# A change to a kernel

A Trainium2 kernel in raw Bass. Each change is traced through the code before it is run; then its result is given, and at the end why.

## The inputs

From the reference program:

~~~python
kernel_name = 'mk_flamingo_gated_d2_seqx_r8_961d6b'
~~~

The reference program's inputs, by name, type and shape:

~~~text
x: float32 [16, 128, 128]
ctx_768: float32 [16, 128, 96]
mask_BxS2_bf1: bool [16, 128]
g_xattn: float32 [2]
g_ffn: float32 [2]
L0_xattn_Wv: float32 [64, 128]
L0_xattn_bv: float32 [64]
L0_xattn_Wt: float32 [64, 96]
L0_xattn_bt: float32 [64]
L0_ffn_w_gate: float32 [512, 128]
L0_ffn_w_up: float32 [512, 128]
L0_ffn_w_down: float32 [128, 512]
L1_xattn_g_norm: float32 [128]
L1_xattn_null_kv: float32 [2, 64]
L1_xattn_Wq: float32 [128, 1024]
L1_xattn_Wkv: float32 [96, 2048]
L1_xattn_Wout: float32 [1024, 128]
L1_xattn_g_out: float32 [128]
L1_ffn_clip_x: float32 [1]
L1_ffn_clip_down: float32 [1]
L1_ffn_w_gate: float32 [352, 128]
L1_ffn_w_up: float32 [352, 128]
L1_ffn_w_down: float32 [128, 352]
~~~

## The kernel

This version passes the check below. Parts that the changes do not touch are left out, as marked.

~~~python
from contextlib import ExitStack
import concourse.bass as bass
from concourse import mybir
ALU = mybir.AluOpType
ACT = mybir.ActivationFunctionType
AX_X = mybir.AxisListType.X
AX_XY = mybir.AxisListType.XY
F32 = mybir.dt.float32
F32R = mybir.dt.float32r
BF16 = mybir.dt.bfloat16
U8 = mybir.dt.uint8
MAGIC = 12582912.0
LN_EPS = 1e-5
COS_EPS = 1e-8
SCALE_FLOOR = 1e-5
QMAX = 127.0
class Signal:
    def __init__(self, sem, per=0, start=0):
        self.sem, self.per, self.start = sem, per, start
    def at(self, k, turn=0):
        return turn * self.per + (k + self.start)
def flamingo_kernel(nc, x, ctx_in, mask, g_xattn, g_ffn, wv0, bv0, wt0, bt0, wg0, wu0, wd0, g_norm, null_kv,
                    wq, wkv, wout, g_out, clip_x, clip_down, wg1, wu1, wd1, out):
    B, S, D = x.shape
    CD = ctx_in.shape[2]
    H0 = wv0.shape[0]
    I0 = wg0.shape[0]
    INNER = wq.shape[1]
    DH = null_kv.shape[1]
    NH = INNER // DH
    I1 = wg1.shape[0]
    P = 128
    assert S == P and D == P and 2 * DH == P
    G = 4
    NG = B // G
    T = G * S
    C0 = I0 // P
    NCH = INNER // P
    HPU = 4
    UPT = 2 * NH // HPU
    NPAIR = B // 2
    VW = DH + 1
    CHUNKS1 = [(0, 128), (128, 128), (256, I1 - 256)]
    NC1 = len(CHUNKS1)
    SMALL_LOADS = 8
    W1_LOADS = 5
    SETUP_V = 18
    ATT_SCALE = float(DH) ** -0.5
    es = ExitStack()
    with es:
        def sb(name, shape, dt=F32):
            return es.enter_context(nc.sbuf_tensor(name, shape, dt))
        def signal(name, per=0, start=None):
            if start is None:
                start = 1 if per else 0
            return Signal(es.enter_context(nc.semaphore(name)), per, start)
        psum = es.enter_context(nc.psum_tensor("psum", [P, 8, 512], F32))
        bank = [psum[:, n, :] for n in range(8)]
        gu_bank = [(bank[5], bank[6]), (bank[4], bank[2])]
        X = sb("X", [P, B, D])
        KT = sb("KT", [P, NCH, B * S])
        V = sb("V", [P, B, NH, VW])
# ... lines 63 to 70 left out
        nw = sb("nw", [NH, D])
        wgT1 = sb("wgT1", [P, I1], BF16)
        wuT1 = sb("wuT1", [P, I1], BF16)
        wdT1 = sb("wdT1", [P, NC1, D], BF16)
        gout_bc = sb("gout_bc", [P, D])
# ... lines 76 to 84 left out
            def __init__(self, name, cols, dt=F32):
                self.t, self.cols, self.at = sb(name, [P, cols], dt), cols, 0
            def carve(self, cols, start=None, dt=None):
                self.at = self.at if start is None else start
                a = self.t[:, self.at:self.at + cols]
                self.at += cols
                assert self.at <= self.cols, (self.at, self.cols)
                return a if dt is None else a.bitcast(dt)
# ... lines 93 to 97 left out
        work = Region("work", 7700 + INNER)
        wgT0 = work.carve(I0 // 2, 0, BF16)
        wuT0 = work.carve(I0 // 2, None, BF16)
        wdT0 = work.carve(I0 // 2, None, BF16).rearrange("p (c d) -> p c d", c=C0)
        t_sb = work.carve(T)
# ... lines 103 to 108 left out
        FREE_EARLY = 7700 - NCH * 2 * S - 4 * 2 * S - 4
# ... lines 110 to 132 left out
        def stage(cols):
            room = B * S - T
            assert cols <= room
            if kat[0] % room + cols > room:
                kat[0] += room - kat[0] % room
            c, at = divmod(kat[0], room)
            kat[0] += cols
            return KT[:, c, T + at:T + at + cols]
        wkv_f = []
        w0 = []
        for _ in range(2):
# ... lines 144 to 153 left out
        gates = stage(6)
        w1 = [stage(NC1 * P) for _ in range(2)] + [stage(I1)]
        go_f = stage(D)
        u1 = [stage(NC1 * P) for _ in range(2)] + [stage(I1)]
        nvb = stage(NCH * NH).rearrange("p (c h) -> p c h", c=NCH)
        mask_f = stage(S)[0:B, :]
        mask_u8 = stage(S // 4)[0:B, :].bitcast(U8)
        XN = KT[:, 0, :].rearrange("p (b d) -> p b d", b=B)
# ... lines 162 to 260 left out
        NKV = NCH + 2 * G
# ... lines 262 to 268 left out
        mn_done = sig("mn_done", UPT)
        null_sub = sig("null_sub", UPT)
        sim_sub = sig("sim_sub", UPT)
# ... lines 272 to 307 left out
        def bcast(col, n):
            k = col.shape[1]
            return col.rearrange("p (k o) -> p k o", o=1).to_broadcast([P, k, n])
        def has(lag, k, first, tail):
            return k < lag if tail else (k >= lag or not first)
        def run_c(eng, step):
            for k in range(UPT):
                step(0, k, first=True)
            with eng.Fori(1, NPAIR - 1) as i:
                for k in range(UPT):
                    step(i, k)
            for k in range(UPT):
                step(NPAIR - 1, k, last=True)
            for k in range(UPT):
                step(NPAIR, k, tail=True)
        def run_d(eng, step):
            step(0, None)
            with eng.Fori(1, NG) as i:
                step(i, i - 1)
            step(None, NG - 1)
        def run_a(eng, step):
            step(0, None)
            with eng.Fori(1, NG) as i:
                step(i, i - 1)
            step(None, NG - 1)
        def settle(eng):
            eng.sem_inc(waits_met.sem, 1)
        block = es.enter_context(nc.Block())
        @block.sync
        def _(sp):
            def load(dst, src, signal_):
                sp.dma_start(dst, src).then_inc(signal_.sem, 16)
# ... lines 340 to 364 left out
            for n, w in enumerate((wg1, wu1)):
                load(w1[n][:, 0:2 * P].rearrange("p (c d) -> p c d", c=2), w[0:2 * P, :].rearrange("(c p) d -> p c d", p=P),
                     ld_w1)
                load(w1[n][0:I1 - 2 * P, 2 * P:3 * P], w[2 * P:I1, :], ld_w1)
            load(w1[2], wd1, ld_w1)
            wo_v = wout.rearrange("(c p) d -> p c d", p=P)
# ... lines 371 to 380 left out
            def keys(turn, hg):
                slot = 2 * (hg % 2)
                sp.dma_start(kTs[:, slot:slot + 2, :],
                             KT[:, 2 * hg:2 * hg + 2, bass.ds(turn * (2 * S), 2 * S)]).then_inc(k_copied[hg].sem, 16)
# ... lines 385 to 418 left out
            def rsqrt(src, mid_buf, dst, scale, eps, n, mid, done, k_mid, turn):
                settle(pool)
                pool.tensor_scalar(mid_buf, src, scale, eps, ALU.mult, ALU.add).then_inc(mid.sem, 1)
                pool.wait_ge(mid.sem, mid.at(k_mid, turn))
                pool.tensor_tensor(dst, mid_buf, half[:, 0:n], ALU.pow).then_inc(done.sem, 1)
            def prepare_weights():
                pool.wait_ge(ld_small.sem, ld_small.at(16 * SMALL_LOADS))
                pool.wait_ge(setup_p.sem, setup_p.at(2))
                pool.tensor_scalar(nvb, nvb, nv_col, None, ALU.mult).then_inc(setup_p.sem, 1)
                pool.wait_ge(ld_wq.sem, ld_wq.at(32))
                pool.tensor_tensor(prod.rearrange("p (h e) -> p h e", h=NH), wq_f.rearrange("p (h e) -> p h e", h=NH),
                                   nk_bc.rearrange("p (o e) -> p o e", o=1).to_broadcast([P, NH, DH]),
                                   ALU.mult).then_inc(setup_p.sem, 1)
                pool.wait_ge(setup_v.sem, setup_v.at(3))
                pool.tensor_copy(V[:, :, :, DH:VW].rearrange("p b h o -> p b (h o)"), bcast(mcol[:, :], NH)).then_inc(setup_p.sem, 1)
            def split_x(turn, pair):
                pool.wait_ge(q_done.sem, q_done.at(0 if turn is None else 4, 0 if turn is None else turn))
                src = xT[:, bass.ds(pair * (2 * S), 2 * S)]
                pool.tensor_copy(xs_hi, src).then_inc(xs_hi_ready.sem, 1)
                pool.wait_ge(xs_hi_ready.sem, xs_hi_ready.at(1 if turn is None else 2, 0 if turn is None else turn))
                settle(pool)
                pool.tensor_tensor(xs_lo, src, xs_hi.bitcast(F32), ALU.subtract).then_inc(xs_ready.sem, 1)
# ... lines 441 to 514 left out
        def _(act):
# ... lines 516 to 527 left out
            def split_wkv(n):
                rows = CD + 1 - n
                act.wait_ge(ld_wkv.sem, ld_wkv.at(16 * 3))
                act.activation(wkv_hi[0:rows, n * INNER:(n + 1) * INNER], wkv_f[n][0:rows, :], ACT.Copy).then_inc(wkv_hi_done.sem, 1)
            def gate_functions():
                act.wait_ge(ld_small.sem, ld_small.at(16 * SMALL_LOADS))
                act.activation(tg[:, 0:4], gates[:, 0:4], ACT.Tanh).then_inc(setup_a.sem, 1)
                act.activation(ex, gates[:, 4:6], ACT.Exp, scale=-1.0).then_inc(setup_a.sem, 1)
            def ternary_out():
                for n, w in enumerate((wgT0, wuT0, wdT0)):
                    act.wait_ge(setup_t.sem, setup_t.at(4 + n))
                    dst = w if n < 2 else w.rearrange("p c d -> p (c d)")
                    act.activation(dst, bank[4 + n], ACT.Identity, bias=-MAGIC).then_inc(setup_a.sem, 1)
            def int8_out():
                for n, w in enumerate((wgT1, wuT1)):
                    act.wait_ge(setup_t.sem, setup_t.at(7 + n))
                    act.activation(w[:, :], bank[4 + n][:, 0:I1], ACT.Identity, bias=-MAGIC).then_inc(setup_a.sem, 1)
                act.wait_ge(setup_t.sem, setup_t.at(9))
                for c, (a, m) in enumerate(CHUNKS1):
                    ins = act.activation(wdT1[0:m, c, :], bank[6][0:m, c * P:(c + 1) * P], ACT.Identity, bias=-MAGIC)
                ins.then_inc(setup_a.sem, 1)
            def kv_evac(i, j):
                act.wait_ge(kv_done.sem, kv_done.at(j + 1, i))
                src = bank[(1, 7)[j % 2]]
                if j < NCH:
                    act.activation(KT[:, j, bass.ds(i * T, T)], src, ACT.Copy).then_inc(kv_out.sem, 1)
                else:
                    b, hf = (j - NCH) // 2, (j - NCH) % 2
                    n = NH // 2
                    dst = V[:, bass.ds(i * G + b, 1), n * hf:n * hf + n, 0:DH].rearrange("p o h e -> p (o h) e")
                    act.activation(dst, src.rearrange("p (h e) -> p h e", h=n), ACT.Copy).then_inc(kv_out.sem, 1)
            def q_evac(count, turn, hg, src):
                act.wait_ge(q_done.sem, q_done.at(count, turn))
                act.activation(qT[:, 2 * hg:2 * hg + 2, :], src.rearrange("p (c t) -> p c t", c=2),
                               ACT.Copy).then_inc(q_out.sem, 1)
            def silu(f, b):
                act.wait_ge(gu_done.sem, gu_done.at(b + 1, f))
                if b == 0:
                    act.wait_ge(htr_done.sem, htr_done.at(0, f))
                act.activation(hbuf[:, b, :], gu_bank[b % 2][0], ACT.Silu, scale=dqg[:, b:b + 1]).then_inc(silu_done.sem, 1)
            def h_quantised(f, b):
                act.wait_ge(htr_done.sem, htr_done.at(b + 1, f))
                if b >= 2:
                    act.wait_ge(down_done.sem, down_done.at(b - 1, f))
                elif b == 0:
                    act.wait_ge(down_done.sem, down_done.at(0, f))
                act.activation(hqT[b % 2].rearrange("p c t -> p (c t)"), bank[5 + b % 2], ACT.Identity,
                               bias=-MAGIC).then_inc(hqT_ready.sem, 1)
# ... lines 576 to 610 left out
                    kv_evac(s, 0)
                    act.wait_ge(v_ready.sem, v_ready.at(1, s))
                    act.wait_ge(norm2_done.sem, norm2_done.at(1, s))
                    act.activation(sq[0:H0, :], v_sb[0:H0, :], ACT.Square).then_inc(sqv_ready.sem, 1)
                if ffn:
                    silu(f, 3)
                else:
                    gate_functions()
                    ternary_out()
                if att:
                    for j in range(1, 5):
                        kv_evac(s, j)
                else:
                    q_evac(1, 0, 0, bank[0])
                    q_evac(2, 0, 1, bank[1])
                if ffn:
                    h_quantised(f, 0)
                    h_quantised(f, 1)
                if att:
                    kv_evac(s, 5)
                if ffn:
                    h_quantised(f, 2)
                if att:
                    kv_evac(s, 6)
                    if not ffn:
                        int8_out()
                if ffn:
                    h_quantised(f, 3)
                if not att:
                    q_evac(3, 0, 2, bank[0])
                    q_evac(4, 0, 3, bank[1])
                if att:
                    for j in range(7, 14):
                        kv_evac(s, j)
                if att:
                    act.wait_ge(xtr_done.sem, xtr_done.at(2, s))
                    act.activation(xqT, bank[3], ACT.Identity, bias=-MAGIC).then_inc(xqT_ready.sem, 1)
                    kv_evac(s, 14)
                    silu(s, 0)
                if ffn:
                    act.wait_ge(xtr3_done.sem, xtr3_done.at(1, f))
                    act.activation(xTs, bank[3], ACT.Identity, scale=gn_col[:, 0:1]).then_inc(xTs_ready.sem, 1)
                if att:
                    kv_evac(s, 15)
                if ffn:
                    act.wait_ge(null_done.sem, null_done.at(1, f))
                    act.activation(null_logit[:, bass.ds(f * G, G), :].rearrange("p b h -> p (b h)"),
                                   bank[2][:, 0:G * NH], ACT.Copy).then_inc(null_ready.sem, 1)
                    act.wait_ge(xTs_ready.sem, xTs_ready.at(1, f))
                    act.activation(xT[:, bass.ds(f * T, T)], xTs, ACT.Copy).then_inc(xT_ready.sem, 1)
                if not ffn:
                    act.wait_ge(setup_v.sem, setup_v.at(SETUP_V))
                    act.wait_ge(setup_t.sem, setup_t.at(11))
                    act.wait_ge(setup_p.sem, setup_p.at(5))
            run_a(act, a_step)
            act.activation(table_out[:, :], tg[:, 0:1], ACT.Exp)
            def c_step(turn, k, first=False, last=False, tail=False):
                if has(3, k, first, tail):
                    m = (k - 3) % UPT
                    act.wait_ge(ot_done.sem, ot_done.at(k - 2, turn))
                    if not first or k >= 5:
                        act.wait_ge(wo_done.sem, wo_done.at(k - 4, turn))
                    act.activation(oTs[m % 2], bank[6][:, 0:2 * S], ACT.Copy).then_inc(ot_out.sem, 1)
                if k == 3 and not first:
                    act.wait_ge(pnt_done.sem, pnt_done.at(0, turn))
                    act.activation(pnT, bank[6][0:NH, 0:2 * S], ACT.Copy).then_inc(pnt_out.sem, 1)
                if has(1, k, first, tail):
                    m = (k - 1) % UPT
                    act.wait_ge(pt_done.sem, pt_done.at(k, turn))
                    if not first or k >= 3:
                        act.wait_ge(pv_done.sem, pv_done.at(k - 2, turn))
                    act.activation(PTs[m % 2], bank[4], ACT.Copy).then_inc(pt_out.sem, 1)
                if not tail:
                    act.wait_ge(sim_sub.sem, sim_sub.at(k + 1, turn))
                    act.wait_ge(null_sub.sem, null_sub.at(k + 1, turn))
                    act.activation(Sx[k % 4], Sx[k % 4], ACT.Exp, scale=ATT_SCALE).then_inc(exp_done.sem, 1)
                if k % 2 == 1 and not last and not tail:
                    q_evac(4 + k // 2 + 1, turn, k // 2, bank[6])
                if k == 3 and not first:
                    act.wait_ge(y_done.sem, y_done.at(0, turn))
                    act.wait_ge(x3_done.sem, x3_done.at(-1, turn))
                    act.activation(yS.rearrange("p b d -> p (b d)"), bank[7][:, 0:2 * D], ACT.Copy).then_inc(y_out.sem, 1)
            run_c(act, c_step)
            def d_step(s, f):
                if f is not None:
                    act.activation(table_out[:, :], sx[:, 0:1], ACT.Silu)
                    for c, (a, m) in enumerate(CHUNKS1):
                        act.wait_ge(d_gu.sem, d_gu.at(c + 1, f))
                        if c != 1:
                            act.wait_ge(d_h.sem, d_h.at(max(c - 1, 0), f))
                        act.activation(sg1[c % 2][0:m, :], bank[1 + 2 * c][0:m, :], ACT.Silu,
                                       scale=dq1[0:m, 0, c:c + 1]).then_inc(d_silu.sem, 1)
                if s is not None:
                    act.wait_ge(d_tr.sem, d_tr.at(1, s))
                    act.wait_ge(d_gu.sem, d_gu.at(0, s))
                    act.activation(xq1, bank[0], ACT.Identity, bias=-MAGIC).then_inc(d_xq.sem, 1)
            act.wait_ge(gmax_v.sem, gmax_v.at(5))
            run_d(act, d_step)
            act.wait_ge(gmax_v.sem, gmax_v.at(9))
            with act.Fori(0, NG // 2) as i:
                for p in range(2):
                    act.wait_ge(e_hq.sem, e_hq.at(p - 1, i))
                    for c0, c1, m in ((0, 2, P), (2, 3, CHUNKS1[2][1])):
                        ins = act.activation(uh[p][0:m, c0:c1, :], Hh[0:m, c0:c1, bass.ds(i * (2 * T) + p * T, T)],
                                             ACT.Identity, bias=MAGIC, scale=sx[0:m, 3:4])
                    ins.then_inc(e_u.sem, 1)
        @block.tensor
        def _(pe):
            for s in (ctx_tr, tT_done, norm2_done, bc_done, xtr_done, xtr3_done, vT_done, dots_done, gu_done, htr_done,
                      down_done, null_done, kv_done, q_done, sim_done, pt_done, pv_done,
                      ot_done, wo_done, pnt_done, y_done, d_tr, d_gu, e_down):
                pe.sem_inc(s.sem, s.start)
            def transpose(dst, src):
                m = src.shape[0]
                return pe.transpose(dst, src, ident[0:m, 0:m])
            def product3(dst, a_hi, a_lo, b_hi, b_lo):
                pe.matmul(dst, a_hi, b_hi, start=True, stop=False)
                pe.matmul(dst, a_hi, b_lo, start=False, stop=False)
                return pe.matmul(dst, a_lo, b_hi, start=False, stop=True)
            pe.wait_ge(ident_ready.sem, ident_ready.at(1))
            pe.wait_ge(ld_l0.sem, ld_l0.at(32))
            pe.wait_ge(setup_v.sem, setup_v.at(2))
            transpose(bank[1][:, 0:B], mask_f).then_inc(setup_t.sem, 1)
            transpose(bank[3][:, 0:H0], wL0[0:H0, :])
            transpose(bank[3][0:CD, H0:2 * H0], wT0[0:H0, :]).then_inc(setup_t.sem, 1)
            def weight_sums():
                pe.wait_ge(setup_v.sem, setup_v.at(4))
                pe.matmul(bank[4][:, 0:3], ones[:, :], ms0[:, 0:3], start=True, stop=True).then_inc(setup_t.sem, 1)
            def ternary_transposes():
                pe.wait_ge(setup_v.sem, setup_v.at(8))
                for n in range(3):
                    for c in range(C0):
                        ins = transpose(bank[4 + n][:, c * P:(c + 1) * P], w0[n][:, c * P:(c + 1) * P])
                    ins.then_inc(setup_t.sem, 1)
            def int8_transposes():
                pe.wait_ge(setup_v.sem, setup_v.at(16))
                for n in range(2):
                    pe.wait_ge(setup_a.sem, setup_a.at(4 + n))
                    for c, (a, m) in enumerate(CHUNKS1):
                        ins = transpose(bank[4 + n][:, a:a + m], u1[n][0:m, c * P:(c + 1) * P])
                    ins.then_inc(setup_t.sem, 1)
                pe.wait_ge(setup_a.sem, setup_a.at(6))
                for c, (a, m) in enumerate(CHUNKS1):
                    ins = transpose(bank[6][0:m, c * P:(c + 1) * P], u1[2][:, a:a + m])
                ins.then_inc(setup_t.sem, 1)
            def null_values_out():
                pe.wait_ge(setup_p.sem, setup_p.at(3))
                pe.wait_ge(ld_wo.sem, ld_wo.at(16))
                pe.wait_ge(setup_a.sem, setup_a.at(7))
                for c in range(NCH):
                    ins = pe.matmul(bank[4][0:NH, 0:D], nvb[:, c, :], wo_f[:, c, :], start=(c == 0), stop=(c == NCH - 1))
                ins.then_inc(setup_t.sem, 1)
                pe.wait_ge(setup_a.sem, setup_a.at(8))
                pe.matmul(bank[5][:, 0:D], rs1[:, 0, 6:7].to_broadcast([P, P]), ident[:, :], start=True,
                          stop=True).then_inc(setup_t.sem, 1)
            def kv(i, j):
                pe.wait_ge(kv_out.sem, kv_out.at(max(j - 1, 0), i))
                dst = bank[(1, 7)[j % 2]]
                if j < NCH:
                    w = slice(j * P, (j + 1) * P)
                    ins = product3(dst, wkv_hi[0:CD + 1, w], wkv_lo[0:CD + 1, w], ca_hi[0:CD + 1, :], ca_lo[0:CD + 1, :])
                else:
                    b, hf = (j - NCH) // 2, (j - NCH) % 2
                    w = slice(INNER + hf * 512, INNER + (hf + 1) * 512)
                    tk = slice(b * S, (b + 1) * S)
                    ins = product3(dst, ca_hi[0:CD, tk], ca_lo[0:CD, tk], wkv_hi[0:CD, w], wkv_lo[0:CD, w])
                ins.then_inc(kv_done.sem, 1)
            def h_transposes(i, b, last=False):
                if last and b < G // 2:
                    pe.wait_ge(uh_last.sem, uh_last.at(b + 1))
                else:
                    pe.wait_ge(uh_ready.sem, uh_ready.at(b + 1 - (G // 2 if last else 0), i))
                if b >= 2:
                    pe.wait_ge(hqT_ready.sem, hqT_ready.at(b - 1, i))
                for c in range(C0):
                    ins = transpose(bank[5 + b % 2][:, c * P:(c + 1) * P], hbuf[:, b, c * P:(c + 1) * P])
                ins.then_inc(htr_done.sem, 1)
            def down(i, b):
                pe.wait_ge(hqT_ready.sem, hqT_ready.at(b + 1, i))
                for c in range(C0):
                    ins = pe.matmul(bank[4][:, b * D:(b + 1) * D], hqT[b % 2][:, c, :], wdT0[:, c, :],
                                    start=(c == 0), stop=(c == C0 - 1))
                ins.then_inc(down_done.sem, 1)
            def q_proj(turn, hg, dst):
                for c in range(2):
                    w = slice((2 * hg + c) * P, (2 * hg + c + 1) * P)
                    ins = product3(dst[:, c * 2 * S:(c + 1) * 2 * S], wq_hi[:, w], wq_lo[:, w], xs_hi, xs_lo)
                ins.then_inc(q_done.sem, 1)
            def scores(turn, k, first=False):
                b, hg = k % 2, k // 2
                pe.wait_ge(q_out.sem, q_out.at(hg + 1, turn))
                pe.wait_ge(k_copied[hg].sem, k_copied[hg].at(16, turn))
                if not first or k >= 2:
                    pe.wait_ge(sim_sub.sem, sim_sub.at(k - 1, turn))
                for j in range(HPU):
                    rows = slice(DH * (j % 2), DH * (j % 2) + DH)
                    tk = slice(b * S, (b + 1) * S)
                    ins = pe.matmul(bank[2 * (k % 2) + j % 2][:, (j // 2) * S:(j // 2 + 1) * S], qT[rows, 2 * hg + j // 2, tk],
                                    kTs[rows, 2 * (hg % 2) + j // 2, tk], start=True, stop=True)
                ins.then_inc(sim_done.sem, 1)
            def gate_up(f, b):
                if b == 0:
                    pe.wait_ge(xqT_ready.sem, xqT_ready.at(1, f))
                    pe.wait_ge(hqT_ready.sem, hqT_ready.at(0, f))
                elif b == 1:
                    pe.wait_ge(x2_ready.sem, x2_ready.at(0, f))
                    pe.wait_ge(null_ready.sem, null_ready.at(0, f))
                else:
                    pe.wait_ge(silu_done.sem, silu_done.at(b - 1, f))
                    pe.wait_ge(h_ready.sem, h_ready.at(b - 1, f))
                gate, up = gu_bank[b % 2]
                pe.matmul(gate, xqT[:, b * S:(b + 1) * S], wgT0, start=True, stop=True)
                pe.matmul(up, xqT[:, b * S:(b + 1) * S], wuT0, start=True, stop=True).then_inc(gu_done.sem, 1)
            def norms(s, k, ready):
                pe.wait_ge(ready.sem, ready.at(1, s))
                pe.wait_ge(norm2_out.sem, norm2_out.at(k, s))
                for b in range(G):
                    ins = pe.matmul(bank[0][:, G * k + b:G * k + b + 1], sq[0:H0, b * S:(b + 1) * S], ones[0:H0, 0:1],
                                    start=True, stop=True)
                ins.then_inc(norm2_done.sem, 1)
            def a_step(s, f):
                att, ffn = s is not None, f is not None
                if ffn:
                    gate_up(f, 1)
                if att:
                    pe.wait_ge(cm_done.sem, cm_done.at(1, s))
                    pe.wait_ge(cos_step.sem, cos_step.at(0, s))
                    if not ffn:
                        pe.wait_ge(setup_v.sem, setup_v.at(3))
                        pe.wait_ge(setup_a.sem, setup_a.at(1))
                    for b in range(G):
                        ins = transpose(bank[0][0:CD, b * S:(b + 1) * S], ctx_g[:, b, :])
                    ins.then_inc(ctx_tr.sem, 1)
                    pe.wait_ge(kv_out.sem, kv_out.at(0, s))
                    for b in range(G):
                        ins = transpose(bank[1][0:CD + 1, b * S:(b + 1) * S], cm_g[:, b, :])
                    ins.then_inc(ctx_tr.sem, 1)
                if ffn:
                    gate_up(f, 2)
                if att:
                    pe.wait_ge(xn_ready.sem, xn_ready.at(1, s))
                    pe.wait_ge(xqT_ready.sem, xqT_ready.at(0, s))
                    if ffn:
                        pe.wait_ge(xTs_ready.sem, xTs_ready.at(0, f))
                    for b in range(G):
                        ins = transpose(bank[3][:, b * S:(b + 1) * S], xn[:, b, :])
                    ins.then_inc(xtr_done.sem, 1)
                    pe.wait_ge(ctxT_ready.sem, ctxT_ready.at(1, s))
                    pe.matmul(bank[0][0:H0, :], wtT0[:, :], ctxT[0:CD, :], start=True, stop=True).then_inc(tT_done.sem, 1)
                    pe.wait_ge(xnT_ready.sem, xnT_ready.at(1, s))
                    pe.matmul(bank[3][0:H0, :], wvT0[:, :], xnT, start=True, stop=True).then_inc(vT_done.sem, 1)
                if not ffn:
                    weight_sums()
                if att:
                    pe.wait_ge(ca_lo_ready.sem, ca_lo_ready.at(1, s))
                    if not ffn:
                        pe.wait_ge(wkv_lo_done.sem, wkv_lo_done.at(1))
                    kv(s, 0)
                    norms(s, 0, sqt_ready)
                if ffn:
                    gate_up(f, 3)
                if att:
                    kv(s, 1)
                    norms(s, 1, sqv_ready)
                    if not ffn:
                        ternary_transposes()
                    kv(s, 2)
                    pe.wait_ge(v_ready.sem, v_ready.at(1, s))
                    if ffn:
                        pe.wait_ge(h_ready.sem, h_ready.at(4, f))
                    for b in range(G):
                        tk = slice(b * S, (b + 1) * S)
                        ins = pe.matmul(bank[2][:, tk], v_sb[0:H0, tk], t_sb[0:H0, tk], start=True, stop=True)
                    ins.then_inc(dots_done.sem, 1)
                    kv(s, 3)
                    pe.wait_ge(rnorm.sem, rnorm.at(1, s))
                    pe.wait_ge(norm2_out.sem, norm2_out.at(2, s))
                    for b in range(G):
                        ins = pe.matmul(bank[0][:, b * S:(b + 1) * S], rn[:, 0, b:b + 1].to_broadcast([P, P]), ident[:, :],
                                        start=True, stop=True)
                    ins.then_inc(bc_done.sem, 1)
                    kv(s, 4)
                if not att:
                    pe.wait_ge(kv_out.sem, kv_out.at(0, NG))
                    pe.wait_ge(wq_split.sem, wq_split.at(2))
                    pe.wait_ge(xs_ready.sem, xs_ready.at(1))
                    q_proj(0, 0, bank[0])
                    q_proj(0, 1, bank[1])
                if ffn:
                    h_transposes(f, 0, last=not att)
                    h_transposes(f, 1, last=not att)
                if att:
                    kv(s, 5)
                if ffn:
                    pe.wait_ge(silu_done.sem, silu_done.at(G, f))
                    down(f, 0)
                    h_transposes(f, 2, last=not att)
                if att:
                    kv(s, 6)
                    if not ffn:
                        int8_transposes()
                if ffn:
                    down(f, 1)
                    h_transposes(f, 3, last=not att)
                if att:
                    kv(s, 7)
                    if not ffn:
                        null_values_out()
                        pe.wait_ge(wkv_lo_done.sem, wkv_lo_done.at(2))
                if ffn:
                    down(f, 2)
                if att:
                    kv(s, 8)
                if ffn:
                    down(f, 3)
                if not att:
                    for hg in (2, 3):
                        pe.wait_ge(q_out.sem, q_out.at(hg - 1))
                        q_proj(0, hg, bank[hg % 2])
                if att:
                    for j in range(9, 14):
                        kv(s, j)
                    pe.wait_ge(u_ready.sem, u_ready.at(1, s))
                    pe.wait_ge(v_ready.sem, v_ready.at(1, s))
                    for b in range(G):
                        ins = transpose(bank[3][:, b * S:(b + 1) * S], u[:, b, :])
                    ins.then_inc(xtr_done.sem, 1)
                    kv(s, 14)
                    gate_up(s, 0)
                if not att:
                    pe.wait_ge(q_out.sem, q_out.at(4))
                    scores(0, 0, first=True)
                if ffn:
                    pe.wait_ge(xn3_ready.sem, xn3_ready.at(1, f))
                    if att:
                        pe.wait_ge(xqT_ready.sem, xqT_ready.at(1, s))
                    for b in range(G):
                        ins = transpose(bank[3][:, b * S:(b + 1) * S], xn3[:, b, :])
                    ins.then_inc(xtr3_done.sem, 1)
                if att:
                    kv(s, 15)
                if ffn:
                    pe.wait_ge(xTs_ready.sem, xTs_ready.at(1, f))
                    if att:
                        pe.wait_ge(cos_step.sem, cos_step.at(2, s))
                    for b in range(G):
                        ins = pe.matmul(bank[2][:, b * NH:(b + 1) * NH], xTs[:, b * S:(b + 1) * S], nq[:, :], start=True,
                                        stop=True)
                    ins.then_inc(null_done.sem, 1)
                if not ffn:
                    pe.wait_ge(setup_v.sem, setup_v.at(SETUP_V))
                    pe.wait_ge(setup_a.sem, setup_a.at(9))
            run_a(pe, a_step)
            def c_step(turn, k, first=False, last=False, tail=False):
                b, hg = k % 2, k // 2
                if not tail and not (first and k == 0):
                    scores(turn, k, first)
                if has(2, k, first, tail):
                    m = (k - 2) % UPT
                    pe.wait_ge(pt_out.sem, pt_out.at(k - 1, turn))
                    if not first or k >= 3:
                        pe.wait_ge(o_out.sem, o_out.at(k - 2, turn))
                    for j in range(HPU):
                        vb = V[:, bass.ds(turn * 2 + (m % 2) + (-2 if k < 2 else 0), 1), HPU * (m // 2) + j, :]
                        ins = pe.matmul(bank[5][:, j * VW:(j + 1) * VW], PTs[m % 2][:, j * S:(j + 1) * S],
                                        vb.rearrange("p o e -> p (o e)"), start=True, stop=True)
                    ins.then_inc(pv_done.sem, 1)
                if has(3, k, first, tail):
                    m = (k - 3) % UPT
                    pe.wait_ge(o_out.sem, o_out.at(k - 2, turn))
                    if not first or k >= 4:
                        pe.wait_ge(ot_out.sem, ot_out.at(k - 3, turn))
                    if k == 4:
                        pe.wait_ge(pnt_out.sem, pnt_out.at(0, turn))
                    if k % 2 == 0 and k > 0 and not last and not tail:
                        pe.wait_ge(q_out.sem, q_out.at(4 + k // 2, turn))
                    if k == 0 and not tail:
                        pe.wait_ge(q_out.sem, q_out.at(4, turn))
                    for j in range(2):
                        ins = transpose(bank[6][:, j * S:(j + 1) * S], on[m % 2][:, j * S:(j + 1) * S])
                    ins.then_inc(ot_done.sem, 1)
                if has(4, k, first, tail):
                    m = (k - 4) % UPT
                    pe.wait_ge(ot_out.sem, ot_out.at(k - 3, turn))
                    if m == 0:
                        pe.wait_ge(y_out.sem, y_out.at(0, turn))
                        pe.wait_ge(wo_landed.sem, wo_landed.at(16))
                    for j in range(2):
                        ins = pe.matmul(bank[7][:, (m % 2) * D:(m % 2 + 1) * D], oTs[m % 2][:, j * S:(j + 1) * S],
                                        wo[:, 2 * (m // 2) + j, :], start=(m == 0 and j == 0), stop=False,
                                        skip_group_check=True)
                    ins.then_inc(wo_done.sem, 1)
                if k == 3 and not first:
                    pe.wait_ge(pnr_done.sem, pnr_done.at(0, turn))
                    if tail:
                        pe.wait_ge(ot_out.sem, ot_out.at(0, turn))
                    else:
                        pe.wait_ge(ot_out.sem, ot_out.at(k - 2, turn))
                    for bb in range(2):
                        ins = transpose(bank[6][0:NH, bb * S:(bb + 1) * S], pnr[:, bb, :])
                    ins.then_inc(pnt_done.sem, 1)
                if has(1, k, first, tail):
                    m = (k - 1) % UPT
                    pe.wait_ge(exp_done.sem, exp_done.at(k, turn))
                    if not first or k >= 2:
                        pe.wait_ge(pt_out.sem, pt_out.at(k - 1, turn))
                    for j in range(HPU):
                        ins = transpose(bank[4][:, j * S:(j + 1) * S], Sx[m % 4][:, j, 0:S])
                    ins.then_inc(pt_done.sem, 1)
                if k % 2 == 1 and not last and not tail:
                    if k == 1:
                        pe.wait_ge(xs_ready.sem, xs_ready.at(2, turn))
                    if not first or k >= 3:
                        pe.wait_ge(ot_out.sem, ot_out.at(k - 2, turn))
                    if k == 3 and not first:
                        pe.wait_ge(pnt_out.sem, pnt_out.at(0, turn))
                    pe.wait_ge(q_out.sem, q_out.at(4 + hg, turn))
                    q_proj(turn, hg, bank[6])
                if k == 3 and not first:
                    pe.wait_ge(pnt_out.sem, pnt_out.at(0, turn))
                    for bb in range(2):
                        ins = pe.matmul(bank[7][:, bb * D:(bb + 1) * D], pnT[:, bb * S:(bb + 1) * S], nw[:, :],
                                        start=False, stop=True, skip_group_check=True)
                    ins.then_inc(y_done.sem, 1)
            wo_landed = ld_wo2
            pe.wait_ge(null_ready.sem, null_ready.at(0, NG))
            run_c(pe, c_step)
            def global_max(n):
                pe.wait_ge(gmax_v.sem, gmax_v.at(1 + 5 * n))
                transpose(bank[7][0:1, 0:P], g1[:, n:n + 1]).then_inc(gmax_t.sem, 1)
                pe.wait_ge(gmax_v.sem, gmax_v.at(2 + 5 * n))
                pe.matmul(bank[7][:, 0:1], ones[0:1, :], gx[0:1, n:n + 1], start=True, stop=True).then_inc(gmax_t.sem, 1)
            global_max(0)
            def d_step(s, f):
                if f is not None:
                    pe.wait_ge(d_xq.sem, d_xq.at(1, f))
                    for c, (a, m) in enumerate(CHUNKS1):
                        pe.wait_ge(d_h.sem, d_h.at(c + 1 - NC1, f))
                        pe.matmul(bank[1 + 2 * c][0:m, :], wgT1[:, a:a + m], xq1, start=True, stop=True)
                        pe.matmul(bank[2 + 2 * c][0:m, :], wuT1[:, a:a + m], xq1, start=True, stop=True).then_inc(d_gu.sem, 1)
                if s is not None:
                    pe.wait_ge(d_u.sem, d_u.at(2, s))
                    pe.wait_ge(d_xq.sem, d_xq.at(0, s))
                    for b in range(G):
                        ins = transpose(bank[0][:, b * S:(b + 1) * S], ud[:, b, :])
                    ins.then_inc(d_tr.sem, 1)
            run_d(pe, d_step)
            global_max(1)
            with pe.Fori(0, NG // 2) as i:
                for p in range(2):
                    pe.wait_ge(e_hq.sem, e_hq.at(p + 1, i))
                    pe.wait_ge(e_mul.sem, e_mul.at(p - 1, i))
                    for b in range(G):
                        for c, (a, m) in enumerate(CHUNKS1):
                            ins = pe.matmul(bank[p][:, b * D:(b + 1) * D], hq1[p][0:m, c, b * S:(b + 1) * S],
                                            wdT1[0:m, c, :], start=(c == 0), stop=(c == NC1 - 1))
                    ins.then_inc(e_down.sem, 1)
        @block.vector
        def _(dve):
            for s in (ca_lo_ready, norm2_out, stats, stats3, xn_ready, xn3_ready, cos_step, quant_step, u_ready, h_ready, hmax_done,
                      hscale, x2_ready, max_done, mn_done, sim_sub,
                      sum_done, rden_done, o_out, stats2, yn_done, xn4_done, gm_done, d_u, d_h,
                      d_hmax, e_cl, e_hq, e_mul):
                dve.sem_inc(s.sem, s.start)
            for k in range(2):
                dve.memset(w1[k][96:P, 2 * P:3 * P], 1.0)
            dve.memset(hgm[:, :], 0.0).then_inc(setup_v.sem, 1)
            dve.wait_ge(ld_mask.sem, ld_mask.at(16))
            dve.tensor_copy(mask_f, mask_u8).then_inc(setup_v.sem, 1)
            dve.wait_ge(setup_t.sem, setup_t.at(1))
            dve.tensor_scalar(not_mcol[:, :], bank[1][:, 0:B], -1.0, 1.0, ALU.mult, ALU.add)
            dve.tensor_copy(mcol[:, :], bank[1][:, 0:B]).then_inc(setup_v.sem, 1)
            def split_wkv(n):
                rows, cols = CD + 1 - n, slice(n * INNER, (n + 1) * INNER)
                dve.wait_ge(wkv_hi_done.sem, wkv_hi_done.at(n + 1))
                dve.tensor_tensor(wkv_lo[0:rows, cols], wkv_f[n][0:rows, :], wkv_hi[0:rows, cols].bitcast(F32),
                                  ALU.subtract).then_inc(wkv_lo_done.sem, 1)
            def weight_sums():
                dve.wait_ge(ld_w0.sem, ld_w0.at(48))
                for k in range(3):
                    ins = dve.tensor_reduce(ms0[:, k:k + 1], w0[k], AX_X, ALU.add, apply_absolute_value=True)
                ins.then_inc(setup_v.sem, 1)
            def ternary_weights():
                dve.wait_ge(setup_t.sem, setup_t.at(3))
                dve.tensor_scalar(ms0[:, 3:6], bank[4][:, 0:3], 1.0 / (I0 * D), SCALE_FLOOR, ALU.mult,
                                  ALU.max).then_inc(setup_v.sem, 1)
                dve.wait_ge(setup_v.sem, setup_v.at(5))
                dve.reciprocal(ms0[:, 0:3], ms0[:, 3:6]).then_inc(setup_v.sem, 1)
                dve.wait_ge(setup_v.sem, setup_v.at(6))
                for k in range(3):
                    ins = dve.tensor_scalar(w0[k], w0[k], ms0[:, k:k + 1], 1.0, ALU.mult, ALU.min)
                ins.then_inc(setup_v.sem, 1)
                dve.wait_ge(setup_v.sem, setup_v.at(7))
                for k in range(3):
                    ins = dve.tensor_scalar(w0[k], w0[k], -1.0, MAGIC, ALU.max, ALU.add)
                ins.then_inc(setup_v.sem, 1)
            def gated_mean():
                dve.wait_ge(setup_a.sem, setup_a.at(2))
                dve.tensor_tensor(ms0[:, 6:7], ms0[:, 5:6], tg[:, 2:3], ALU.mult).then_inc(setup_v.sem, 1)
            def small_weights():
                dve.wait_ge(setup_a.sem, setup_a.at(3))
                dve.wait_ge(setup_p.sem, setup_p.at(4))
                dve.tensor_reduce(nq[:, :], prod.rearrange("p (h e) -> p h e", h=NH), AX_X, ALU.add).then_inc(setup_v.sem, 1)
                dve.tensor_scalar(gout_bc[:, :], go_f, tg[:, 1:2], None, ALU.mult)
                dve.tensor_scalar(tg[:, 4:6], ex, 1.0, None, ALU.add).then_inc(setup_v.sem, 1)
                dve.wait_ge(setup_v.sem, setup_v.at(11))
                dve.reciprocal(tg[:, 4:6], tg[:, 4:6]).then_inc(setup_v.sem, 1)
            def int8_weights():
                dve.wait_ge(ld_w1.sem, ld_w1.at(16 * W1_LOADS))
                for k in range(2):
                    dve.tensor_reduce(rs1[:, 0, 3 * k:3 * k + 3], w1[k].rearrange("p (c d) -> p c d", c=NC1), AX_X,
                                      ALU.max, apply_absolute_value=True)
                dve.tensor_reduce(rs1[:, 0, 6:7], w1[2], AX_X, ALU.max, apply_absolute_value=True).then_inc(setup_v.sem, 1)
                dve.wait_ge(setup_v.sem, setup_v.at(13))
                dve.tensor_scalar(rs1[:, 0, 0:7], rs1[:, 0, 0:7], 1.0 / QMAX, None, ALU.mult).then_inc(setup_v.sem, 1)
                dve.wait_ge(setup_v.sem, setup_v.at(14))
                dve.reciprocal(rs1[:, 1, 0:7], rs1[:, 0, 0:7]).then_inc(setup_v.sem, 1)
                dve.wait_ge(setup_v.sem, setup_v.at(15))
                for k in range(2):
                    for c in range(NC1):
                        dve.tensor_scalar(u1[k][:, c * P:(c + 1) * P], w1[k][:, c * P:(c + 1) * P],
                                          rs1[:, 1, 3 * k + c:3 * k + c + 1], MAGIC, ALU.mult, ALU.add)
                dve.tensor_scalar(u1[2], w1[2], rs1[:, 1, 6:7], MAGIC, ALU.mult, ALU.add).then_inc(setup_v.sem, 1)
            def null_values():
                dve.wait_ge(setup_t.sem, setup_t.at(10))
                dve.tensor_copy(nw[:, :], bank[4][0:NH, 0:D]).then_inc(setup_v.sem, 1)
                dve.wait_ge(setup_t.sem, setup_t.at(11))
                dve.tensor_scalar(swd_bc[:, :], bank[5][:, 0:D], tg[:, 3:4], None, ALU.mult).then_inc(setup_v.sem, 1)
            def row(g, b):
                return X[:, bass.ds(g * G + b, 1), :].rearrange("p o d -> p (o d)")
            def ln_stats(g, st_, mv_, signal_, base):
                settle(dve)
                for b in range(G):
                    dve.bn_stats(st_[:, b, :], row(g, b)).then_inc(signal_.sem, 1)
                dve.wait_ge(signal_.sem, signal_.at(base + G, g))
                settle(dve)
                for b in range(G):
                    dve.bn_aggr(mv_[:, b, :], st_[:, b, :]).then_inc(signal_.sem, 1)
            def ln_scale(g, dst, mv_, rstd_, signal_):
                for b in range(G):
                    ins = dve.tensor_scalar(dst[:, b, :], row(g, b), mv_[:, b, 0:1], rstd_[:, b:b + 1], ALU.subtract, ALU.mult)
                ins.then_inc(signal_.sem, 1)
            def h_product(f, b):
                dve.wait_ge(silu_done.sem, silu_done.at(b + 1, f))
                dve.tensor_tensor(hbuf[:, b, :], hbuf[:, b, :], gu_bank[b % 2][1], ALU.mult).then_inc(h_ready.sem, 1)
            def h_max(f, b):
                dve.wait_ge(h_ready.sem, h_ready.at(b + 1, f))
                return dve.tensor_reduce(hm[:, b:b + 1], hbuf[:, b, :], AX_X, ALU.max, apply_absolute_value=True)
            def norm2_copy(s, k):
                dve.wait_ge(norm2_done.sem, norm2_done.at(k + 1, s))
                dve.tensor_copy(n2[:, k, :], bank[0][:, G * k:G * k + G]).then_inc(norm2_out.sem, 1)
# ... lines 1162 to 1342 left out
            def global_scale(n, src, col, clip):
                dve.tensor_reduce(g1[:, n:n + 1], src, AX_X, ALU.max).then_inc(gmax_v.sem, 1)
                dve.wait_ge(gmax_t.sem, gmax_t.at(1 + 2 * n))
                dve.tensor_reduce(gx[0:1, n:n + 1], bank[7][0:1, 0:P], AX_X, ALU.max).then_inc(gmax_v.sem, 1)
                dve.wait_ge(gmax_t.sem, gmax_t.at(2 + 2 * n))
                dve.tensor_scalar(sx[:, col:col + 1], bank[7][:, 0:1], tg[:, clip:clip + 1], 1.0 / QMAX, ALU.mult,
                                  ALU.mult).then_inc(gmax_v.sem, 1)
                dve.wait_ge(gmax_v.sem, gmax_v.at(3 + 5 * n))
                dve.reciprocal(sx[:, col + 1:col + 2], sx[:, col:col + 1]).then_inc(gmax_v.sem, 1)
# ... lines 1352 to 1357 left out
            def d_product(f, c):
                m = CHUNKS1[c][1]
                dve.wait_ge(d_silu.sem, d_silu.at(c + 1, f))
                dve.scalar_tensor_tensor(out=Hh[0:m, c, bass.ds(f * T, T)], in0=bank[2 + 2 * c][0:m, :],
                                         scalar=dq1[0:m, 1, c:c + 1], in1=sg1[c % 2][0:m, :], op0=ALU.mult,
                                         op1=ALU.mult).then_inc(d_h.sem, 1)
            def d_max(f, c):
                m = CHUNKS1[c][1]
                dve.wait_ge(d_h.sem, d_h.at(c + 1, f))
                return dve.tensor_reduce(hgm[0:m, bass.ds(f * NC1 + c, 1)], Hh[0:m, c, bass.ds(f * T, T)], AX_X, ALU.max,
                                         apply_absolute_value=True)
# ... lines 1369 to 1407 left out
_INS = ['x', 'ctx_768', 'mask_BxS2_bf1', 'g_xattn', 'g_ffn', 'L0_xattn_Wv', 'L0_xattn_bv', 'L0_xattn_Wt', 'L0_xattn_bt',
# ... lines 1409 to 1411 left out
def kernel(**inputs):
# ... lines 1413 to 1417 left out
    for name in _INS:
# ... lines 1419 to 1422 left out
        args.append(nc.dram_tensor(f"in_{name}", a.shape, mybir.dt.from_np(a.dtype), kind="ExternalInput").ap())
    shape = inputs['x'].shape
    args.append(nc.dram_tensor("out_x", shape, F32, kind="ExternalOutput").ap())
# ... lines 1426 to 1429 left out
~~~

## The check

Each version is built for the chip and then run in the instruction-level simulator with its race detector on. The run must end, and the outputs must be finite and agree with the reference within bounds. A version can fail by a data race, a semaphore race, a deadlock, NaN or inf, wrong values, a read of memory that it has not written, or a refusal by the build. The simulator fills memory that was never written with NaN and refuses most reads of bytes that still belong to an earlier tile. The race detector takes semaphore waits and drains, with what follows from them, as order. Queue order serves between TensorE's matmuls and transposes, except in the row-tile case below; on another engine it does not order a compute instruction's write after an earlier compute instruction's read, whatever the distance. It also counts as data races, when nothing orders them, two engines on one PSUM bank and 32-partition quadrant, reads included; two matmuls from different row tiles of one tiling mode into one bank and quadrant; and two Pool instructions in which different Q7 cores both read or both write the same 16 partitions, the cores being counted from each operand's start partition. A wait on an engine's compute instruction covers its earlier compute instructions. Most reads of SBUF or PSUM bytes last written under another tensor's name are refused, padding included.

## Change 1, to the kernel above

~~~diff
--- before.py
+++ after.py
@@ -808,6 +808,9 @@
                     ins = pe.matmul(bank[2 * (k % 2) + j % 2][:, (j // 2) * S:(j // 2 + 1) * S], qT[rows, 2 * hg + j // 2, tk],
                                     kTs[rows, 2 * (hg % 2) + j // 2, tk], start=True, stop=True)
                 ins.then_inc(sim_done.sem, 1)
+            def keep_clock(n):
+                for _ in range(n):
+                    pe.matmul(bank[7][:, 0:I1], wgT1[:, 0:P], wuT1[:, :], start=True, stop=True)
             def gate_up(f, b):
                 if b == 0:
                     pe.wait_ge(xqT_ready.sem, xqT_ready.at(1, f))
@@ -940,6 +943,7 @@
                 if not att:
                     pe.wait_ge(q_out.sem, q_out.at(4))
                     scores(0, 0, first=True)
+                    keep_clock(11)
                 if ffn:
                     pe.wait_ge(xn3_ready.sem, xn3_ready.at(1, f))
                     if att:
@@ -947,6 +951,8 @@
                     for b in range(G):
                         ins = transpose(bank[3][:, b * S:(b + 1) * S], xn3[:, b, :])
                     ins.then_inc(xtr3_done.sem, 1)
+                if not att:
+                    keep_clock(3)
                 if att:
                     kv(s, 15)
                 if ffn:
@@ -957,6 +963,8 @@
                         ins = pe.matmul(bank[2][:, b * NH:(b + 1) * NH], xTs[:, b * S:(b + 1) * S], nq[:, :], start=True,
                                         stop=True)
                     ins.then_inc(null_done.sem, 1)
+                if not att:
+                    keep_clock(2)
                 if not ffn:
                     pe.wait_ge(setup_v.sem, setup_v.at(SETUP_V))
                     pe.wait_ge(setup_a.sem, setup_a.at(9))
~~~

### Trace

1. Hunks in order.
 - Hunk 1 defines `keep_clock(n)`: n matmuls into `bank[7][:, 0:I1]`, stationary `wgT1[:, 0:P]`, moving `wuT1[:, :]`, `start=True, stop=True`, no wait or increment.
 - Hunk 2 calls it with 11 after `scores(0, 0, first=True)`, under `not att`.
 - Hunk 3 calls it with 3 after the `xn3` transposes into bank 3.
 - Hunk 4 calls it with 2 after the null-logit matmuls into bank 2.

2. How often do the calls run? `run_a` issues `step(0, None)`, a loop of `step(i, i - 1)`, then `step(None, NG - 1)`. Only the last has `s` None, so `not att` holds once: 11 + 3 + 2 = 16 matmuls. None sits in the loop body.

3. Are the operands legal? `wgT1` and `wuT1` are SBUF tensors `[P, I1]` in BF16. The stationary operand is 128 by 128, the moving one 128 by I1. `CHUNKS1` has its third chunk at 256 with I1 - 256 rows, loaded into a 128-partition tile, so I1 is at most 384. The fp32 output takes at most 1536 bytes of the 2048-byte bank and covers 128 partitions. Both inputs have K = 128, and shapes agree.

4. Who wrote the weights? `int8_out` writes `w[:, :]` from `bank[4 + n][:, 0:I1]`, all 128 partitions. The transposes fill `a:a + m` for (0,128), (128,128), (256,I1-256), so every column holds data. PE ends its first step with `pe.wait_ge(setup_a.sem, setup_a.at(9))`. Counting increments, `int8_transposes` waits for 4, 5 and 6 as the ternary banks are freed, and `null_values_out` waits for 7 and 8 to reuse banks 4 and 5; those are the `wgT1` and `wuT1` copies, and 9 follows the `wdT1` copies. Both weights are therefore complete before the loop begins. No printed line writes them again, and the new reads beside later PE reads are harmless.

5. Is bank 7 still being read by ScalarE when the first added matmul lands? `kv` uses `bank[(1, 7)[j % 2]]`, so j = 15 writes bank 7 and `kv_evac(s, 15)` reads it. Per turn there are 16 increments, matching `NKV = NCH + 2 * G` with eight chunks and G = 4. In the last step PE passes `pe.wait_ge(kv_out.sem, kv_out.at(0, NG))`, the base of turn NG, before `q_proj(0, 0, bank[0])`. It demands every evacuation of all NG turns, including the last j = 15. The added writes come later on PE, and no `kv` runs in that step.

6. Could any other engine use bank 7 then? ScalarE in its last A step reads banks 0, 1, 5, 6, 3 and 2, plus `gu_bank` tiles in 5 and 4. None is 7. Pool has no PSUM route. DVE's A step is left out; its printed helpers use banks 0, 4 and 5 and `gu_bank` up tiles 6 and 2. With no PE value placed in bank 7 after the evacuations, the printed code gives DVE nothing to fetch there, but its unseen lines cannot be checked.

7. Do the 16 writes collide with PE neighbours? `scores` goes to banks 0 and 1 by `2 * (k % 2) + j % 2` with k = 0, the `xn3` transposes to bank 3, the null logits to bank 2. The added matmuls span the whole array, so among themselves they are one row tile, and the queue orders their overwrites. Earlier K = CD writes of bank 7 are separated by the evacuation wait as well.

8. Does the residue damage the bank 7 accumulation in phase C? The first user is at turn 0, k = 4, m = 0: `start=(m == 0 and j == 0), stop=False`. The k = 3 `pnT` product is skipped on the first turn. According to the Trainium skill's page on PSUM, a first-flag matmul clears the written bits over the whole 2 KiB bank in the quadrants it writes, here all four. Thus columns 0:D are overwritten by j = 0, and j = 1 adds. At m = 1, columns D:2D have clear bits and are overwritten first. Columns 256:I1 keep residue, but `y_out` copies only `bank[7][:, 0:2 * D]`. With D = 128 that is 0:256. Nothing leaks.

9. Can counts or waits shift? The added instructions carry no increments. `sim_done`, `xtr3_done` and `null_done` are attached to the `ins` of their own matmuls before each call. PE merely issues later work later, and nothing required by its next waits depends on the added group, so no cycle forms. Each added group is opened and closed by its own flags.

10. Weighing: the riskiest access is the first write of bank 7 against ScalarE's j = 15 read, closed by `kv_out.at(0, NG)`; the residue is closed by the start flag of the first `wo` matmul. The remaining doubt is hidden DVE code. The forecast is a pass, with the extra products serving only to keep the PE clock up.

Verdict before the run: it passes the check (chance of passing: 94 in 100).

### Result

The version passed the check.

## Why change 1 passed

A near version failed with a data race:

~~~text
RaceCondition: Single-core race (core 0)
WRITE(work) without proper synchronization with prior op READ(work) which is PE instruction #588, but this WRITE is only synchronized with PE instructions through #574.
Prior Instruction I-2026 :  PE Matmult out=[dt.float32@psum_set+3584:[[4096, 128], [1, 512]]] in=[dt.bfloat16@work_set+512:[[17448, 128], [1, 512]], dt.bfloat16@work_set:[[17448, 128], [1, 128]]] start_tensor_calc=True stop_tensor_calc=True tile_size=(128, 128) tile_position=(0, 0) 
[cut]
~~~

From that version to this one:

~~~diff
--- before.py
+++ after.py
@@ -811,5 +811,5 @@
             def keep_clock(n):
                 for _ in range(n):
-                    pe.matmul(bank[7], wgT0[:, 0:P], wuT0, start=True, stop=True)
+                    pe.matmul(bank[7][:, 0:I1], wgT1[:, 0:P], wuT1[:, :], start=True, stop=True)
             def gate_up(f, b):
                 if b == 0:
@@ -944,5 +944,5 @@
                     pe.wait_ge(q_out.sem, q_out.at(4))
                     scores(0, 0, first=True)
-                    keep_clock(8)
+                    keep_clock(11)
                 if ffn:
                     pe.wait_ge(xn3_ready.sem, xn3_ready.at(1, f))
@@ -953,5 +953,5 @@
                     ins.then_inc(xtr3_done.sem, 1)
                 if not att:
-                    keep_clock(2)
+                    keep_clock(3)
                 if att:
                     kv(s, 15)
~~~

The version holds because the added products read only `wgT1` and `wuT1`, tensors declared outside `work` by their own `sb(...)` calls. ScalarE fills both in `int8_out`, PE waits for `setup_a.at(9)` at the end of its first step, and no printed line writes them afterwards. So no later write needs an order after the added reads, which carry no increment.

The near version read `wgT0[:, 0:P]` and `wuT0`. Both are carved from the region: `wgT0 = work.carve(I0 // 2, 0, BF16)` sits at offset 0 and `wuT0` next to it. Its message shows the PE matmul reading `work_set` and `work_set+512`, writing `psum_set+3584`, which is bank 7 (7 × 512). The race is a later WRITE of `work`, synchronized with PE only through #574, while the matmul is #588. The writing instruction is cut from the message; a later-phase reuse of the region is likely. Of the three lines that differ, two only raise the counts, from 8 to 11 and from 2 to 3; the third, `pe.matmul(bank[7][:, 0:I1], wgT1[:, 0:P], wuT1[:, :], ...)`, takes the reads out of `work`.

Bank 7 is safe against the printed evacuations through `pe.wait_ge(kv_out.sem, kv_out.at(0, NG))`. The first `wo` matmul, with `start=(m == 0 and j == 0)`, then clears the bits for its whole bank.

On a chip. No chip run of this version is shown, and a pass in the simulator leaves that open.

The trace in hindsight. The forecast was right. Step 4 holds the deciding fact, "No printed line writes them again", though it treats the later-writer side in one sentence and never sets these tensors against the reused `work` region. Step 10 ranks the bank 7 write as the riskiest access; the near run shows that the source operands were the sharper risk. Steps 5 and 8 close the bank and its residue from printed lines. Step 6 rested on left-out DVE lines, and the pass settles that doubt for the simulator.

To carry over. When filler matmuls without an increment are added, check who next overwrites their source operands as well as their output bank, and prefer sources outside a region that later phases reuse.
